# A change to a kernel

A Trainium2 kernel in raw Bass. Each change is traced through the code before it is run; then its result is given, and at the end why.

## The inputs

From the reference program:

~~~python
kernel_name = 'mk_hybrid_d1_jaxref_r8_1a0f43'
~~~

The reference program's inputs, by name, type and shape:

~~~text
L0_attn_a_x: float32 [2, 1024, 256]
L0_attn_a_Wq: float32 [256, 256]
L0_attn_a_Wk: float32 [256, 256]
L0_attn_a_Wv: float32 [256, 256]
L0_attn_a_Wo: float32 [256, 256]
L0_attn_b_attn_norm_w: float32 [256]
L0_attn_b_Wq: float32 [256, 256]
L0_attn_b_Wk: float32 [256, 256]
L0_attn_b_Wv: float32 [256, 256]
L0_attn_b_conv_q: float32 [256, 4]
L0_attn_b_conv_k: float32 [256, 4]
L0_attn_b_conv_v: float32 [256, 4]
L0_attn_b_Wbeta: float32 [32, 256]
L0_attn_b_out_norm_w: float32 [256]
L0_attn_b_Wout: float32 [256, 256]
L0_attn_b_mlp_norm_w: float32 [256]
L0_attn_b_Wgate: float32 [704, 256]
L0_attn_b_Wup: float32 [704, 256]
L0_attn_b_Wdown: float32 [256, 704]
L0_ffn_w_up_q: int32 [1024, 256]
L0_ffn_w_up_scale: float32 [1024, 4]
L0_ffn_b_up: float32 [1024]
L0_ffn_w_up_lora_a: float32 [256, 16]
L0_ffn_w_up_lora_b: float32 [16, 1024]
L0_ffn_w_down_q: int32 [256, 1024]
L0_ffn_w_down_scale: float32 [256, 16]
L0_ffn_b_down: float32 [256]
L0_ffn_w_down_lora_a: float32 [1024, 16]
L0_ffn_w_down_lora_b: float32 [16, 256]
~~~

## The kernel

This version passes the check below. Parts that the changes do not touch are left out, as marked.

~~~python
import concourse.bass as bass
from concourse import mybir
from contextlib import ExitStack
F32 = mybir.dt.float32
BF16 = mybir.dt.bfloat16
I32 = mybir.dt.int32
ACT = mybir.ActivationFunctionType
ALU = mybir.AluOpType
AX = mybir.AxisListType
B, T, D = 2, 1024, 256
H, DK = 32, 8
W = 128
NB = T // W
BT = B * W
KT = D // 128
HH = D // 128
HPH = H // HH
FF = 1024
FT = FF // 128
RANK = 16
QBLK = 64
INTER = 704
IT = (INTER + 127) // 128
TAPS = 4
C = 4
NC_ = W // C
VH = 2
VR = DK // VH
PAIRS_K = [(i, j) for j in range(C - 1) for i in range(j + 1, C)]
KV = DK + VR
PAIRS_Q = [(i, j) for i in range(C) for j in range(i + 1)]
NPK, NPQ = len(PAIRS_K), len(PAIRS_Q)
# ... lines 33 to 35 left out
SROWS = DK * len(PIECE_PAIRS)
MROW = SROWS
PADROW = SROWS + 3
BIG = 1e30
LOG_EXP_SET = "natural_log_exp_and_others"
SILU_SET = "silu_and_others"
LN_EPS, RMS_EPS, L2_MIN2 = 1e-5, 1e-6, 1e-24
HALF = FT // 2
SUB = 32
# ... lines 45 to 57 stand in the diff
    with ExitStack() as ctx:
        def sb(name, shape, dt=F32):
            return ctx.enter_context(nc.sbuf_tensor(name, shape, dt))
        def sem(name):
            return ctx.enter_context(nc.semaphore(name))
# ... lines 63 to 84 left out
        wdown_b = sb("wdown_b", [128, IT, D])
# ... lines 86 to 88 left out
        w_dn = sb("w_dn", [128, FT, D])
# ... lines 90 to 99 left out
        rstd = sb("rstd", [128, B])
# ... lines 101 to 113 left out
        hid_c = sb("hid_c", [128, HALF, BT])
        sqk = sb("sqk", [128, 2, HH * BT])
        conv = sb("conv", [128, 3, HH * BT])
# ... lines 117 to 119 left out
        q_stack = sb("q_stack", [128, RING, HPH, W], BF16)
# ... lines 121 to 125 left out
        m_rows = sb("m_rows", [3 * HPH, 2, W], BF16)
# ... lines 127 to 142 left out
        lane_buf = sb("lane_buf", [128, NC_ * VR * C * (DK + 1)])
# ... lines 144 to 146 left out
        state = sb("state", [128, NC_ + 1, VR, DK, C + 1])
        out_terms = lane_buf[:, 0:VR * W // 2 * (DK + C)].rearrange("p (v c i e) -> p v c i e", v=VR, i=C, e=DK + C)
# ... lines 149 to 151 left out
        gate = probs[:, 0].rearrange("p (i t) -> p i t", i=2)
        bank = [ctx.enter_context(nc.psum_tensor(f"bank{i}", [128, 512], F32)) for i in range(8)]
        score_bank = (bank[3], bank[4])
        late_bank = (bank[4], bank[7])
# ... lines 156 to 193 left out
        pieces_out = sem("pieces_out")
# ... lines 195 to 202 left out
        m_copied = sem("m_copied")
        m_in = [sem(f"m_in{r}") for r in range(RING)]
# ... lines 205 to 255 left out
        act_ready = sem("act_ready")
        mlp_done = sem("mlp_done")
# ... lines 258 to 264 stand in the diff
        inner = [(i, min(128, INTER - 128 * i)) for i in range(IT)]
        N_UNITS = B * H // 2
# ... lines 267 to 295 left out
        block = ctx.enter_context(nc.Block())
        def terms_of(engine, cs, steps=range(C)):
# ... lines 298 to 305 stand in the diff
                    u_l[:, cs].rearrange("p c v j -> p v c j"), ALU.mult)
            return last
        def x2(n):
# ... lines 309 to 318 stand in the diff
            return (n * NG + g) // RING + 1
        @block.sync
        def _(sp):
            def load_x(n):
                if n >= 2:
                    sp.wait_ge(turned, n * 3 - 3)
                sp.dma_start(x_next, x_v[n:n + 1].rearrange("n p b d -> (n p) b d")).then_inc(x_loaded, 16)
            def load_residual(n):
                sp.wait_ge(x_used, n + 1)
                sp.dma_start(x_in[:], x_v[n:n + 1].rearrange("n p b d -> (n p) b d")).then_inc(x_again, 16)
            def load_stacks(n, g):
                b, hh = divmod(g, HH)
                r = slot(n, g)
                sp.dma_start(q_stack[MROW:MROW + 3, r], a["zero_rows"]).then_inc(stacks_in[r], 16)
# ... lines 333 to 344 left out
            def load_pad(n, r):
                sp.dma_start(k_stack[PADROW:PADROW + 1, r],
                             a["pad_row"][:, n * W:(n + 2) * W].rearrange("a (o t) -> a o t", o=1)
                             .broadcast_to([1, HPH, 2 * W])).then_inc(pad_in[r], 16)
            def next_stacks(n, g):
                sp.wait_ge(scores2, (n * NG + g - RING + 1) * UPG)
# ... lines 351 to 353 left out
            def pieces_to_dram(n):
                sp.wait_ge(piece3, n * 2 + 2)
                for p in range(3):
                    sp.dma_start(q_pieces[n, p].rearrange("h b p t -> p (h b) t"),
                                 pieces[:, 0, p, :].rearrange("p (a t) -> p a t", t=W)).then_inc(pieces_out, 16)
# ... lines 359 to 364 stand in the diff
                             o_l.rearrange("p v c i -> p (v c i)")).then_inc(o_out, 16)
            def outputs_in(n):
                sp.wait_ge(o_out, n * 16 + 16)
                for hh in range(HH):
                    sp.dma_start(o_t[:, hh], lane_o[:, hh].rearrange("b p t -> p b t")).then_inc(o_in, 16)
            def to_lanes_dma(n, after_c):
# ... lines 371 to 375 left out
                sp.wait_ge(silu_ready, n * 3 + 3)
                out(2, lane_v)
                sp.wait_ge(unit_ready, n * 2 + 1)
# ... lines 379 to 382 left out
                if after_c:
                    sp.wait_ge(wout_done, n)
                def into(src, dst):
                    sp.dma_start(dst[:].rearrange("p k t -> p (k t)"),
                                 src.rearrange("b hh (h o d) t -> (b hh h) o (d t)", o=1, d=DK)
                                 .broadcast_to([B * H, VH, DK * W])).then_inc(lanes_in, 16)
                into(lane_k, k_l)
                sp.dma_start(v_l.rearrange("p k t -> p (k t)"),
                             lane_v.rearrange("b hh (h v) t -> (b hh h) (v t)", v=VR)).then_inc(lanes_in, 16)
                into(lane_q, q_l)
            def body(t, scan=True, tail=True, following=True, front=True):
# ... lines 394 to 396 left out
                if front:
# ... lines 398 to 410 stand in the diff
                    to_lanes_dma(n, scan)
                if tail:
                    sp.wait_ge(out_ready, t)
                    sp.dma_start(out_v[t - 1:t].rearrange("n p b d -> (n p) b d"), x2(t - 1)
                                 ).then_inc(out_stored, 16)
            for dst, src in early:
                sp.dma_start(dst, src).then_inc(early_in, 16)
            load_x(0)
            for dst, src in consts:
                sp.dma_start(dst, src).then_inc(consts_in, 16)
            sp.wait_ge(zeroed, 1)
            for p in range(3):
                sp.dma_start(k_pieces[0, p, :, :, :, 0].rearrange("h b p t -> p (h b) t"),
                             q_stack[:, 0, 0:HH * B, :]).then_inc(pad_out, 16)
            for dst, src in plain:
                sp.dma_start(dst, src).then_inc(weights_in, 16)
            for i, m in inner:
                sp.dma_start(wdown_b[0:m, i, :], a["wdown_b"][128 * i:128 * i + m, :]).then_inc(weights_in, 16)
            load_residual(0)
            pieces_to_dram(0)
            sp.wait_ge(pieces_out, 144)
            sp.wait_ge(pad_out, 48)
            sp.wait_ge(stack_init, 2)
            for g in range(RING):
                load_stacks(0, g)
# ... lines 436 to 441 stand in the diff
                body(t)
            body(NB - 2, front=False)
            body(NB - 1, following=False, front=False)
            body(NB, scan=False, following=False, front=False)
            sp.wait_ge(out_stored, 16 * NB)
        @block.gpsimd
        def _(pool):
            pool.memset(q_stack[:], 0.0).then_inc(zeroed, 1)
# ... lines 450 to 455 left out
            pool.memset(state[:, NC_], 0.0).then_inc(zeroed, 1)
# ... lines 457 to 472 left out
            def residual(n):
                pool.wait_ge(y_ready, n + 1)
                pool.tensor_tensor(x2(n), x2(n), z(n), ALU.add).then_inc(xy_ready, 1)
# ... lines 476 to 480 left out
            def pair_rows(n):
                pool.wait_ge(pairs_copied, n + 1)
                at = NPK
                for i in range(C):
                    last = pool.tensor_copy(mm_[:, i, 0:i + 1, :], pair_l[:, at:at + i + 1, :])
                    at += i + 1
# ... lines 487 to 507 stand in the diff
            for t in range(1, NB - 1):
                body(t)
            body(NB - 1, following=False)
            body(NB, scan=False, following=False)
        @block.scalar
        def _(act):
            nc.scalar.preload_act_table_set(LOG_EXP_SET)
            act.dma_start(qk_staged, a["wqkv_a"][:, 0:2 * D].rearrange("(k p) n -> p k n", p=128)).then_inc(early_in, 16)
# ... lines 516 to 539 left out
            def norm_next(n):
                act.wait_ge(vars_next, n + 1)
                rsqrt(rstd[:], mv[:, :, 1], lnv[:], 0, 1.0).then_inc(rstd_next, 1)
# ... lines 543 to 551 left out
            def turn_c(n, k):
                act.wait_ge(turned_c, n * 2 + k)
                act.copy(feat_c[:].rearrange("p k b t -> p (k b t)"), bank[7][:]).then_inc(feat_c_ready, 1)
# ... lines 555 to 566 left out
            def values_out(n):
                act.wait_ge(qkv_done, n * 3 + 3)
                for b in range(B):
                    last = act.copy(v_ext[:, b, 1, :, 0:DK],
                                    bank[6][:, b * D:(b + 1) * D].rearrange("p (h d) -> p h d", d=DK))
                last.then_inc(v_done, 1)
            def max_rows(n, g):
                act.wait_ge(m_turned, n * NG + g + 1)
# ... lines 575 to 584 stand in the diff
                               scale=float(DK) ** -0.5).then_inc(exp_done, 1)
            def out_rows(n, g):
                act.wait_ge(pv_done, n * NG + g + 1)
# ... lines 588 to 601 stand in the diff
                        if u == NEXT_AT["queries"]:
                            piece_first(n + 1, 0, after_p)
                        if u == NEXT_AT["keys"]:
                            piece_first(n + 1, 1, after_p)
                        for s in range(2):
                            if u == NEXT_AT["second"] + s:
                                piece_second(n + 1, s)
                            if u == NEXT_AT["third"] + s:
# ... lines 610 to 622 stand in the diff
                act.wait_ge(hid_done, n * FT + i + 1)
                act.activation(hid[:, i, :], bank[1 + i % 2][:, 0:BT], ACT.Relu,
                               bias=b_up[:, i:i + 1]).then_inc(hid_ready, 1)
            def norms_z(n):
# ... lines 627 to 630 left out
                rsqrt(rstd[:], lnv[:], lnt[:], 1, 1.0 / D).then_inc(sq_rstd, 1)
# ... lines 632 to 644 left out
            def silu_twice(n, s):
                act.wait_ge(conv_ready, n * 3 + s + 1)
                done(act.activation(conv[:, s], conv[:, s], ACT.Silu))
                act.activation(conv[:, s], conv[:, s], ACT.Silu).then_inc(silu_ready, 1)
                if s < 2:
                    act.wait_ge(silu_ready, n * 3 + s + 1)
                    act.activation(sqk[:, s], conv[:, s], ACT.Square).then_inc(sq_ready, 1)
            def l2_norms(n):
                for s in range(2):
                    act.wait_ge(ss_done, n * 2 + s + 1)
                    done(act.activation(sqk[:, s], bank[1 + s][:], ACT.Relu, bias=eps[:, 2:3]))
                    done(act.activation(sqk[:, s], sqk[:, s], ACT.Ln, bias=eps[:, 3:4]))
                    act.activation(sqk[:, s], sqk[:, s], ACT.Exp, scale=-0.5).then_inc(rn_ready, 1)
            def pairs_out(n):
                act.wait_ge(pairs_done, n + 1)
                act.copy(pair_l.rearrange("p a c -> p (a c)"), bank[6][:]).then_inc(pairs_copied, 1)
            def output_squares(n):
                act.wait_ge(o_in, n * 32 + 32)
                act.activation(o_n, o_t, ACT.Square).then_inc(osq_ready, 1)
            def output_rstd(n):
                act.wait_ge(oss_done, n + 1)
                rsqrt(rs_o[:], bank[6][:, 0:BT], rs_o[:], 1, 1.0 / D).then_inc(ors_ready, 1)
            def y_stats(n):
                act.wait_ge(y_ready, n + 1)
                for b in range(B):
                    done(act.activation(sq[:], z(n)[:, b], ACT.Square, accum_out=lnv_y[:, b:b + 1]))
                rsqrt(rstd_y[:], lnv_y[:], lnt_y[:], 1, 1.0 / D).then_inc(rstd_y_ready, 1)
            def y_scale(n):
                act.wait_ge(rstd_y_ready, n + 1)
                act.wait_ge(o_turned, min(n + 3, NB) * NG)
                for b in range(B):
                    last = act.activation(tok_c[:, b], z(n)[:, b], ACT.Copy, scale=rstd_y[:, b:b + 1])
                last.then_inc(tok_c_ready, 1)
            def gate_of(n, i):
                m = inner[i][1]
                act.wait_ge(gu_done, n * IT + i + 1)
                if i >= 2:
                    act.wait_ge(act_ready, n * IT + i - 1)
                act.activation(gate[0:m, i % 2], late_bank[i % 2][0:m, 0:BT], ACT.Silu).then_inc(gate_ready, 1)
            def norm_c(n):
                act.wait_ge(var_c_ready, n + 1)
# ... lines 686 to 709 stand in the diff
                    gate_of(s, 2)
# ... lines 711 to 720 left out
                if following:
                    norms_z(n)
                    turn_a(n, 3)
# ... lines 724 to 731 stand in the diff
                    raw_of(n, 2)
                    if scan:
# ... lines 734 to 762 stand in the diff
            for k in range(KT):
                last = act.copy(wqkv_a[:, k, 0:2 * D].rearrange("p (a d h) -> p a d h", d=DK, h=HPH),
                                qk_staged[:, k].rearrange("p (a h d) -> p a d h", d=DK, h=HPH))
# ... lines 766 to 775 left out
            values_out(0)
# ... lines 777 to 782 stand in the diff
            for t in range(1, NB - 2):
                body(t)
            body(NB - 2, front=False)
            body(NB - 1, following=False, front=False)
            body(NB, scan=False, following=False, front=False)
        MAX_AT = {}
# ... lines 789 to 797 stand in the diff
            def mark(ins):
# ... lines 799 to 824 left out
            def norm_next_vars(n):
                dve.wait_ge(x_loaded, n * 16 + 16)
                variance(x_next, stats, mv, vars_next)
            def norm_next_apply(n):
                subtract_scale(x_next, tok_next, mv, rstd, rstd_next, n + 1).then_inc(tok_next_ready, 1)
# ... lines 830 to 835 left out
            def max_piece(n, g, step, before):
# ... lines 837 to 848 left out
            def max_pieces(n, g):
                before = None
                for step in range(4):
                    before = max_piece(n, g, step, before)
# ... lines 853 to 912 left out
            def products(n, hh):
# ... lines 914 to 917 left out
                at = 0
# ... lines 919 to 929 left out
            def til_first(n):
                dve.wait_ge(lanes_in, n * 48 + 48)
                dve.wait_ge(beta_ready, n + 1)
                for src, width, lo in ((k_l, DK, 0), (v_l, VR, DK)):
                    last = dve.scalar_tensor_tensor(
                        out=til[:, :, :, lo:lo + width].rearrange("p c i k -> p k (c i)"), in0=src[:], scalar=-1.0,
                        in1=beta_l[:].rearrange("p (o t) -> p o t", o=1).broadcast_to([128, width, W]),
                        op0=ALU.mult, op1=ALU.mult)
                mark(last)
            def pair_scale(n):
                dve.wait_ge(pairs_copied, n + 1)
                bc = beta_l[:].rearrange("p (c i) -> p i c", i=C)
                at = 0
                for j in range(C - 1):
                    m = C - 1 - j
                    last = dve.scalar_tensor_tensor(out=pair_l[:, at:at + m, :], in0=pair_l[:, at:at + m, :], scalar=-1.0,
                                                    in1=bc[:, j + 1:C], op0=ALU.mult, op1=ALU.mult)
                    at += m
                mark(last)
                done(dve.tensor_copy(state[:, 0, :, :, C], state[:, NC_, :, :, C]))
            def til_column(n, j):
                m = C - 1 - j
                at = PAIRS_K.index((j + 1, j))
                g = pair_l[:, at:at + m, :].rearrange("p i (c o) -> p c i o", o=1).broadcast_to([128, NC_, m, KV])
                done(dve.tensor_tensor(tmp_til[:, :, 0:m], g, til[:, :, j:j + 1].broadcast_to([128, NC_, m, KV]), ALU.mult))
                last = dve.tensor_tensor(til[:, :, j + 1:C], til[:, :, j + 1:C], tmp_til[:, :, 0:m], ALU.add)
                if j == C - 2:
                    mark(last)
                    dve.wait_ge(vstep, steps)
                    dve.nop().then_inc(tm_ready, 1)
                else:
                    done(last)
# ... lines 962 to 968 stand in the diff
                        max_unit(n + dn, u)
                if at in OUT_AT:
                    out_scale(n, OUT_AT[at])
                return before
            def scan(n, lo, hi, following, front):
# ... lines 974 to 978 left out
                for c in range(lo, hi):
                    at = mark(dve.tensor_tensor(
# ... lines 981 to 986 left out
                    at = mark(dve.tensor_reduce(u_l[:, c], first[:, c], AX.X, ALU.add))
# ... lines 988 to 990 left out
                    at = mark(dve.tensor_tensor(
# ... lines 992 to 997 left out
                    at = mark(dve.tensor_reduce(state[:, c + 1, :, :, C], state[:, c], AX.X, ALU.add))
# ... lines 999 to 1004 left out
            def reduce_terms(half):
                cs = slice(half * NC_ // 2, (half + 1) * NC_ // 2)
# ... lines 1007 to 1015 left out
            def second_sums(before):
                dve.wait_ge(vstep, before)
                reduce_terms(1).then_inc(o_ready, 1)
            def output_norm(n):
                dve.wait_ge(ors_ready, n + 1)
                dve.wait_ge(oss_done, n + 1)
                for hh in range(HH):
                    last = dve.scalar_tensor_tensor(out=o_n[:, hh].rearrange("p b t -> p (b t)"),
                                                    in0=o_t[:, hh].rearrange("p b t -> p (b t)"), scalar=-1.0,
                                                    in1=rs_o[:], op0=ALU.mult, op1=ALU.mult)
                last.then_inc(on_ready, 1)
            def y_of(n):
                dve.wait_ge(wout_done, n + 1)
                dve.tensor_tensor(flat2(z(n)), bank[6][:], flat2(z(n)), ALU.add).then_inc(y_ready, 1)
# ... lines 1030 to 1038 stand in the diff
                dve.wait_ge(xy_ready, n + 1)
                done(dve.tensor_tensor(flat2(x2(n)), bank[5][:], flat2(x2(n)), ALU.add))
                variance(x2(n), stats_c, mv_c, var_c_ready)
            def third_apply(n):
                subtract_scale(x2(n), tok_c, mv_c, rstd_c, rstd_c_ready, n + 1).then_inc(tok_c_ready, 1)
            def result(n):
                dve.wait_ge(ffn_c_done, n + 1)
                dve.wait_ge(x3b_ready, n + 1)
                dve.tensor_tensor(flat2(x2(n)), bank[5][:], flat2(x2(n)), ALU.add).then_inc(out_ready, 1)
            def body(t, has_scan=True, tail=True, following=True, front=True):
# ... lines 1049 to 1064 stand in the diff
                    other = None
# ... lines 1066 to 1072 stand in the diff
                    out_scale(n, 3)
                    dve.wait_ge(o_scaled, n * 4 + 4)
# ... lines 1075 to 1093 left out
                if has_scan:
                    step = first_sums(t)
                if tail:
                    act_of(s, 2)
                for i in range(C):
                    if has_scan:
                        step = second_terms(i, step)
# ... lines 1101 to 1110 left out
                    z_of(n)
                if front:
# ... lines 1113 to 1139 stand in the diff
            dve.nop().then_inc(x_used, 1)
            dve.wait_ge(early_in, 16 * (len(early) + 2))
            norm_next_vars(0)
            dve.tensor_scalar(nidentb[:], ident[:], -1.0, None, ALU.mult).then_inc(nident_ready, 1)
            norm_next_apply(0)
# ... lines 1145 to 1147 left out
            dve.tensor_scalar(q_stack[:], q_stack[:], stack_cols[:, 0:1], None, ALU.add).then_inc(stack_init, 1)
# ... lines 1149 to 1168 left out
            dve.wait_ge(weights_in, 16 * (len(plain) + IT))
            for k in range(KT):
                for w, i in ((wqkv_b[:, k], 0), (wbeta[:, k], 0), (wout_b[:, k], 1), (wgu[:, k], 2)):
                    last = dve.tensor_scalar(w, w, norm_w[:, i, k:k + 1], None, ALU.mult)
            last.then_inc(weights_scaled, 1)
            for g in range(DONE_EARLY):
# ... lines 1175 to 1180 stand in the diff
            for t in range(1, NB - 2):
                body(t)
            body(NB - 2, front=False)
# ... lines 1184 to 1186 left out
        def _(pe):
            f = feat[:].rearrange("p k b t -> p k (b t)")
            fc = feat_c[:].rearrange("p k b t -> p k (b t)")
            def turn(src, dst_bank):
                for k in range(KT):
                    for b in range(B):
                        at = (k * B + b) * W
                        last = pe.transpose(dst_bank[:, at:at + W], src[:, b, k * 128:(k + 1) * 128], ident[:])
                return last
            def turn_a(n, k):
                pe.wait_ge(tok_ready, n * 3 + k)
                turn(tok, bank[0]).then_inc(turned, 1)
                pe.wait_ge(feat_ready, n * 3 + k)
            def turn_next(n):
                pe.wait_ge(tok_next_ready, n + 1)
                turn(tok_next, bank[7]).then_inc(turned_next, 1)
            def turn_c(n, k):
                pe.wait_ge(tok_c_ready, n * 2 + k)
                turn(tok_c, bank[7]).then_inc(turned_c, 1)
            def to_tokens(dst, src, w, tiles):
                for b in range(B):
                    for k, m in tiles:
# ... lines 1209 to 1220 stand in the diff
                    pe.wait_ge(feat_next, n + 1)
                    if n >= 2:
                        pe.wait_ge(pairs_copied, n - 1)
                for hh in range(HH):
                    for k in range(KT):
                        last = pe.matmul(bank[6 + s][:, hh * BT:(hh + 1) * BT],
                                         wqkv_a[:, k, s * D + hh * 128:s * D + (hh + 1) * 128],
                                         fc[:, k], start=(hh == 0 and k == 0), stop=(k == KT - 1),
                                         skip_group_check=True)
                last.then_inc(qkv_done, 1)
            def leave_out(n, s, j, piece, rest):
                pe.wait_ge(piece, n * 2 + s + 1)
                pe.matmul(bank[6 + s][:], nidentb[:], pieces[:, s, j], start=False, stop=True,
                          skip_group_check=True).then_inc(rest, 1)
# ... lines 1235 to 1266 left out
            def turn_max(n, g):
                pe.wait_ge(mpieces_ready, n * NG + g + 1)
                if n or g:
                    pe.wait_ge(m_copied, n * NG + g)
                if g == DONE_EARLY and n + 1 < NB:
                    pe.wait_ge(piece3, n * 2 + 4)
                pe.transpose(max_bank[0:3 * HPH, 0:W], mpieces[:, g].rearrange("p j h -> p (j h)"),
                             identb[:]).then_inc(m_turned, 1)
            def scores(n, u):
                g, v = divmod(u, UPG)
                r = slot(n, g)
                if u == 0 and n:
                    pe.wait_ge(raw_ready, n * 3)
                if v == 0:
                    pe.wait_ge(m_in[r], turns(n, g) * 48)
                if u >= 2 or n:
                    pe.wait_ge(exp_done, n * N_UNITS + u - 1)
                pb = score_bank[u % 2]
                pe.matmul(pb[:], identb[:], tri_mask[:].rearrange("p (o t) -> p o t", o=1)
                          .broadcast_to([128, 2, 2 * W]), start=True, stop=False, skip_group_check=True)
                for hp in range(2):
                    for kb in range(2):
                        at = (hp * 2 + kb) * W
                        last = pe.matmul(pb[:, at:at + W], k_stack[:, r, 2 * v + hp, kb * W:(kb + 1) * W],
                                         q_stack[:, r, 2 * v + hp, :], start=False, stop=True,
                                         skip_group_check=True)
                last.then_inc(scores2, 1)
            def values(n, u):
                g, v = divmod(u, UPG)
                pe.wait_ge(exp_done, n * N_UNITS + u + 1)
                if v == 0 and g:
                    pe.wait_ge(o_copied, n * NG + g)
# ... lines 1299 to 1307 left out
            def turn_out(n, g):
                pe.wait_ge(o_copied, n * NG + g + 1)
                if g:
                    pe.wait_ge(o_scaled, n * NG + g)
# ... lines 1312 to 1314 left out
            def attention(n, after_p, front):
                pe.wait_ge(v_done, n + 1)
                for u in range(N_UNITS + 1):
                    dn, *vs = PASS1.get(u, (2,))
                    if dn == 0 or dn == 1 and front:
                        for v in vs:
# ... lines 1321 to 1328 stand in the diff
                        if u == NEXT_AT["queries"]:
                            queries_keys(n + 1, 0)
                        if u == NEXT_AT["keys"]:
                            queries_keys(n + 1, 1)
                        for s in range(2):
                            if u == NEXT_AT["second"] - 1 + s:
                                leave_out(n + 1, s, 0, piece1, rest1)
                            if u == NEXT_AT["third"] - 1 + s:
# ... lines 1337 to 1342 stand in the diff
                        values(n, u - 1)
# ... lines 1344 to 1353 left out
                turn(tok, bank[0]).then_inc(turned, 1)
# ... lines 1355 to 1361 stand in the diff
                    pe.wait_ge(max_done, (n + 1) * N_UNITS + 2 * UPG)
# ... lines 1363 to 1366 left out
            def ffn_up(n, i):
                if i >= 2:
                    pe.wait_ge(hid_ready, n * FT + i - 1)
                for k in range(KT):
                    last = pe.matmul(bank[1 + i % 2][:, 0:BT], w_up[:, k, i * 128:(i + 1) * 128],
                                     f[:, k], start=(k == 0), stop=(k == KT - 1))
                last.then_inc(hid_done, 1)
# ... lines 1374 to 1380 stand in the diff
                    for k in range(KT):
                        last = pe.matmul(bank[4][b * H * VH:(b + 1) * H * VH, 0:W], wbeta[:, k, :], feat[:, k, b, :],
                                         start=(k == 0), stop=(k == KT - 1))
                last.then_inc(projb_done, 1)
# ... lines 1385 to 1394 left out
            def square_sums(n):
                for s in range(2):
                    pe.wait_ge(raw_ready, n * 3 + s + 1)
                    pe.wait_ge(sq_ready, n * 2 + s + 1)
                    pe.matmul(bank[1 + s][:], head_sum[:], sqk[:, s], start=True, stop=True).then_inc(ss_done, 1)
            def pairs(n):
                if n:
                    pe.wait_ge(y_ready, n)
                for hh in range(HH):
                    pe.wait_ge(prod_ready, n * HH + hh + 1)
                    for b in range(B):
                        g = b * HH + hh
                        last = pe.matmul(bank[6][:], to_lanes[:, g], prodk[:, hh, b].rearrange("p a c -> p (a c)"),
                                         start=(hh == 0 and b == 0), stop=(hh == HH - 1 and b == B - 1))
                last.then_inc(pairs_done, 1)
# ... lines 1410 to 1417 left out
            def output_product(n):
                pe.wait_ge(on_ready, n + 1)
                pe.wait_ge(ors_ready, n + 1)
                to_tokens(bank[6], o_n.rearrange("p k b t -> p k (b t)"), wout_b,
                          [(k, 128) for k in range(KT)]).then_inc(wout_done, 1)
            def gate_up(n, i):
# ... lines 1424 to 1426 left out
                if i >= 2:
                    pe.wait_ge(act_ready, n * IT + i - 1)
                for g in range(2):
                    for k in range(KT):
                        last = pe.matmul(late_bank[i % 2][0:m, g * BT:(g + 1) * BT],
                                         wgu[:, k, g * INTER + 128 * i:g * INTER + 128 * i + m],
                                         fc[:, k], start=(k == 0), stop=(k == KT - 1))
# ... lines 1434 to 1440 stand in the diff
                        pe.wait_ge(feat_c_ready, n * 2 + 2)
                        if following:
                            pe.wait_ge(beta_exp, n + 3)
                    if i >= 2:
                        pe.wait_ge(hid_c_ready, n * FT + i - 1)
                    for k in range(KT):
# ... lines 1447 to 1463 stand in the diff
                    for i in range(3):
# ... lines 1465 to 1475 left out
                    ffn_down(n)
# ... lines 1477 to 1505 stand in the diff
            pe.wait_ge(early_in, 16 * (len(early) + 2))
# ... lines 1507 to 1603 left out
~~~

## The check

Each version is built for the chip and then run in the instruction-level simulator with its race detector on. The run must end, and the outputs must be finite and agree with the reference within bounds. A version can fail by a data race, a semaphore race, a deadlock, NaN or inf, wrong values, a read of memory that it has not written, or a refusal by the build. The simulator fills memory that was never written with NaN and refuses most reads of bytes that still belong to an earlier tile.

## Change 1, to the kernel above

~~~diff
--- before.py
+++ after.py
@@ -45,13 +45,13 @@
 SPAN = W + SUB
 VE = DK + 1
 RING = 3
-BEGIN = 8
-PASS1 = {14: (0, 0, 1), 15: (0, 2, 3), 16: (0, 4, 5), 17: (0, 6, 7)}
-PASS1.update({25 + v: (1, v) for v in range(8)})
+BEGIN = 5
+PASS1 = {13: (0, 0, 1), 14: (0, 2, 3), 15: (0, 4, 5), 16: (0, 6, 7)}
+PASS1.update({20 + v: (1, v) for v in range(8)})
 DONE_EARLY = 3
-NEXT_AT = {"rstd": 3, "turn": 6, "queries": 8, "keys": 9, "second": 11, "third": 13}
-PAIRS_AT = 4
-TURN_AT = 20
+NEXT_AT = {"turn": 1, "queries": 3, "keys": 4, "second": 6, "third": 8}
+TURN_AT = 19
+TURN_NEXT_AT = 30
 UPG = HPH // 2
 NG = B * HH
 def layer_program(nc, a):
@@ -258,7 +258,6 @@
         x3b_ready = sem("x3b_ready")
         hid_c_done = sem("hid_c_done")
         hid_c_ready = sem("hid_c_ready")
-        ffn_c_half = sem("ffn_c_half")
         ffn_c_done = sem("ffn_c_done")
         out_ready = sem("out_ready")
         out_stored = sem("out_stored")
@@ -298,8 +297,13 @@
             qc = q_l[:].rearrange("p k (c i) -> p i c k", i=C)
             n_c = cs.stop - cs.start
             for i in steps:
-                for v in range(VR):
-                    engine.tensor_tensor(out_terms[:, v, :, i, 0:DK], state[:, cs, v, :, C], qc[:, i, cs, :], ALU.mult)
+                if engine is nc.vector:
+                    engine.tensor_tensor(out_terms[:, :, :, i, 0:DK],
+                                         state[:, cs, :, :, C].rearrange("p c v k -> p v c k"),
+                                         qc[:, i:i + 1, cs, :].broadcast_to([128, VR, n_c, DK]), ALU.mult)
+                else:
+                    for v in range(VR):
+                        engine.tensor_tensor(out_terms[:, v, :, i, 0:DK], state[:, cs, v, :, C], qc[:, i, cs, :], ALU.mult)
                 last = engine.tensor_tensor(
                     out_terms[:, :, :, i, DK:DK + C],
                     mm_[:, i, :, cs].rearrange("p j (o c) -> p o c j", o=1).broadcast_to([128, VR, n_c, C]),
@@ -309,10 +313,13 @@
             return x2_ring[:, n % 3]
         def z(n):
             return z_ring[:, n % 2]
-        def inner_tile(m, i):
+        def late_tile(n, m, i):
             if i < HALF:
                 return hid_c[0:m, i]
-            return conv[0:m, 2, (i - HALF) * BT:(i - HALF + 1) * BT]
+            at = (i - HALF) * BT
+            if n < NB - 2:
+                return lane_buf[0:m, VR * W // 2 * (DK + C) + at:VR * W // 2 * (DK + C) + at + BT]
+            return conv[0:m, 1:3].rearrange("p s t -> p (s t)")[:, at:at + BT]
         def slot(n, g):
             return (n * NG + g) % RING
         def turns(n, g):
@@ -359,6 +366,11 @@
                     for late in range(2):
                         sp.dma_start(k_pieces[n + late, p, :, :, :, 1 - late].rearrange("h b p t -> p (h b) t"),
                                      pieces[:, 1, p, :].rearrange("p (a t) -> p a t", t=W)).then_inc(pieces_out, 16)
+            def load_max(n, g):
+                sp.wait_ge(m_copied, n * NG + g + 1)
+                for j in range(3):
+                    sp.dma_start(q_stack[MROW + j:MROW + j + 1, slot(n, g)], m_rows[j * HPH:(j + 1) * HPH, g % 2, :]
+                                 ).then_inc(m_in[slot(n, g)], 16)
             def outputs_out(n):
                 sp.wait_ge(o_ready, n + 1)
                 sp.dma_start(lane_o.rearrange("b hh (h v) t -> (b hh h) (v t)", v=VR),
@@ -398,13 +410,19 @@
                     pieces_to_dram(n + 1)
                     sp.wait_ge(pieces_out, n * 144 + 288)
                     next_stacks(n + 1, 0)
+                if following:
+                    load_max(n, 3)
+                if front:
                     next_stacks(n + 1, 1)
+                    load_max(n + 1, 0)
                     next_stacks(n + 1, 2)
+                    load_max(n + 1, 1)
                 if scan:
                     outputs_out(t)
                     outputs_in(t)
                 if front:
                     load_residual(n + 1)
+                    load_max(n + 1, 2)
                 if n + 2 < NB:
                     load_x(n + 2)
                 if following:
@@ -436,6 +454,8 @@
                 load_pad(0, g)
             sp.wait_ge(tok_next_ready, 1)
             load_x(1)
+            for g in range(DONE_EARLY):
+                load_max(0, g)
             body(-1, scan=False, tail=False)
             body(0, tail=False)
             for t in range(1, NB - 2):
@@ -487,21 +507,26 @@
                 last.then_inc(pairs_kept, 1)
             def values_til(n):
                 pool.wait_ge(tm_ready, n + 1)
+                if n >= 2:
+                    pool.wait_ge(ffn_c_done, n - 1)
                 pool.tensor_copy(first[:, :, :, :, DK], til[:, :, :, DK:KV].rearrange("p c i v -> p c v i")
                                  ).then_inc(til_ready, 1)
             def body(t, scan=True, tail=True, following=True):
                 nonlocal steps
                 steps = 0
                 if scan:
-                    pair_rows(t)
-                    values_til(t)
                     first_terms(t)
                 if following:
                     ffn_bias(t + 1)
+                if scan and following:
+                    residual(t)
                 if tail:
                     ffn_bias_c(t - 1)
-                if scan:
+                if scan and not following:
                     residual(t)
+                if following:
+                    pair_rows(t + 1)
+                    values_til(t + 1)
                 pool.sem_clear(gstep)
             body(-1, scan=False, tail=False)
             body(0, tail=False)
@@ -575,10 +600,6 @@
                 if n * NG + g >= 2:
                     act.wait_ge(m_in[slot(n, g - 2)], turns(n, g - 2) * 48)
                 act.copy(m_rows[:, g % 2], max_bank[0:3 * HPH, 0:W]).then_inc(m_copied, 1)
-                act.wait_ge(m_copied, n * NG + g + 1)
-                for j in range(3):
-                    act.dma_start(q_stack[MROW + j:MROW + j + 1, slot(n, g)], m_rows[j * HPH:(j + 1) * HPH, g % 2, :]
-                                  ).then_inc(m_in[slot(n, g)], 16)
             def exp_of(n, u):
                 act.wait_ge(scores2, n * N_UNITS + u + 1)
                 act.activation(probs[:, u % 2], score_bank[u % 2][:], ACT.Exp,
@@ -588,14 +609,9 @@
                 if g:
                     act.wait_ge(o_turned, n * NG + g)
                 act.copy(o_rows, bank[5][:]).then_inc(o_copied, 1)
-            def attention(n, after_p, front):
+            def attention(n, after_p, tail, front):
                 for u in range(N_UNITS):
                     exp_of(n, u)
-                    if front:
-                        if u == NEXT_AT["rstd"]:
-                            norm_next(n + 1)
-                    if u == PAIRS_AT and after_p:
-                        pairs_out(n - 1)
                     if front:
                         if u == NEXT_AT["turn"]:
                             turn_next(n + 1)
@@ -610,13 +626,16 @@
                                 piece_third(n + 1, s)
                     if u == TURN_AT:
                         max_rows(n, 3)
+                    if u == TURN_NEXT_AT and front:
+                        max_rows(n + 1, 0)
                     if u and u % UPG == 0:
                         out_rows(n, u // UPG - 1)
                 out_rows(n, NG - 1)
                 done(act.copy(v_ext[:, :, 0, :, 0:DK], v_ext[:, :, 1, :, 0:DK]))
+                if tail:
+                    y_scale(n - 2)
                 turn_a(n, 1)
                 if front:
-                    max_rows(n + 1, 0)
                     values_out(n + 1)
                     max_rows(n + 1, 1)
             def relu_a(n, i):
@@ -686,24 +705,21 @@
                 rsqrt(rstd_c[:], mv_c[:, :, 1], lnv_c[:], 0, 1.0).then_inc(rstd_c_ready, 1)
             def relu_c(n, i):
                 act.wait_ge(hid_c_done, n * FT + i + 1)
-                if i == HALF:
-                    act.wait_ge(ffn_c_half, n + 1)
-                act.activation(hid_c[:, i % HALF, :], late_bank[i % 2][:, 0:BT], ACT.Relu,
+                act.activation(late_tile(n, 128, i), late_bank[i % 2][:, 0:BT], ACT.Relu,
                                bias=b_up[:, i:i + 1]).then_inc(hid_c_ready, 1)
             def body(t, scan=True, tail=True, following=True, front=True):
                 nonlocal steps
                 steps = 0
                 n, s = t + 1, t - 1
                 if following:
-                    attention(n, scan, front)
-                elif scan:
-                    pairs_out(t)
-                if tail:
-                    y_scale(s)
+                    attention(n, scan, tail, front)
+                if tail:
+                    if not following:
+                        y_scale(s)
+                    turn_c(s, 1)
                 if following:
                     norm_a(n, 1)
                 if tail:
-                    turn_c(s, 1)
                     nc.scalar.preload_act_table_set(SILU_SET)
                     gate_of(s, 0)
                     gate_of(s, 1)
@@ -724,8 +740,6 @@
                     beta_exp_of(n)
                     raw_of(n, 0)
                     raw_of(n, 1)
-                if tail:
-                    norm_c(s)
                 if front:
                     max_rows(n + 1, 2)
                 if following:
@@ -734,29 +748,26 @@
                         output_squares(t)
                         output_rstd(t)
                     nc.scalar.preload_act_table_set(SILU_SET)
+                    for i in range(3):
+                        silu_twice(n, i)
+                    nc.scalar.preload_act_table_set(LOG_EXP_SET)
+                if tail:
+                    norm_c(s)
+                if following:
+                    l2_norms(n)
+                    if scan:
+                        y_stats(t)
                 if tail:
                     turn_c(s, 2)
-                if following:
-                    silu_twice(n, 0)
-                if tail:
-                    relu_c(s, 0)
-                    relu_c(s, 1)
-                if following:
-                    silu_twice(n, 1)
-                if tail:
-                    relu_c(s, 2)
-                    relu_c(s, 3)
-                if following:
-                    silu_twice(n, 2)
-                    nc.scalar.preload_act_table_set(LOG_EXP_SET)
-                    l2_norms(n)
-                if tail:
-                    for i in range(HALF, FT):
+                    for i in range(FT):
                         relu_c(s, i)
-                if scan:
-                    if not following:
-                        output_squares(t)
-                        output_rstd(t)
+                if n + 2 < NB:
+                    norm_next(n + 2)
+                if following:
+                    pairs_out(n)
+                if scan and not following:
+                    output_squares(t)
+                    output_rstd(t)
                     y_stats(t)
                 act.sem_clear(astep)
             act.wait_ge(early_in, 16 * (len(early) + 2))
@@ -777,6 +788,7 @@
             act.wait_ge(weights_in, 16 * (len(plain) + IT))
             for g in range(DONE_EARLY):
                 max_rows(0, g)
+            norm_next(1)
             act.sem_clear(astep)
             body(-1, scan=False, tail=False)
             body(0, tail=False)
@@ -789,9 +801,10 @@
         for step, (dn, *vs) in PASS1.items():
             for at, v in enumerate(vs):
                 MAX_AT[4 * (step - BEGIN) + 1 + 2 * at] = (dn, v + (0 if dn else DONE_EARLY * UPG))
-        PIECES_AT = {4 * (18 - BEGIN) + k: (0, 3, k) for k in range(4)}
+        PIECES_AT = {4 * (17 - BEGIN) + k: (0, 3, k) for k in range(4)}
+        PIECES_AT.update({4 * (28 - BEGIN) + k: (1, 0, k) for k in range(4)})
         OUT_AT = {4 * (step - BEGIN) + 2: g for g, step in enumerate((11, 19, 27))}
-        CUTS = N_UNITS + 1 - BEGIN, 28, 29, NC_
+        CUTS = N_UNITS + 1 - BEGIN, 30, 31, NC_
         @block.vector
         def _(dve):
             steps = 0
@@ -962,7 +975,8 @@
             def between(n, at, before, front):
                 if at in PIECES_AT:
                     dn, g, step = PIECES_AT[at]
-                    before = max_piece(n + dn, g, step, before)
+                    if front or not dn:
+                        before = max_piece(n + dn, g, step, before)
                 if at in MAX_AT:
                     dn, u = MAX_AT[at]
                     if front or not dn:
@@ -1030,9 +1044,7 @@
             def act_of(n, i):
                 m = inner[i][1]
                 dve.wait_ge(gate_ready, n * IT + i + 1)
-                if i == HALF and n + 3 < NB:
-                    dve.wait_ge(pieces_out, n * 144 + 576)
-                dve.tensor_tensor(inner_tile(m, i), late_bank[i % 2][0:m, BT:2 * BT], gate[0:m, i % 2],
+                dve.tensor_tensor(late_tile(n, m, i), late_bank[i % 2][0:m, BT:2 * BT], gate[0:m, i % 2],
                                   ALU.mult).then_inc(act_ready, 1)
             def third_residual(n):
                 dve.wait_ge(mlp_done, n + 1)
@@ -1049,16 +1061,6 @@
                 nonlocal steps
                 steps = 0
                 n, s = t + 1, t - 1
-                if front:
-                    norm_next_vars(n + 1)
-                if has_scan:
-                    til_first(t)
-                if front:
-                    norm_next_apply(n + 1)
-                if has_scan:
-                    pair_scale(t)
-                    for j in range(C - 1):
-                        til_column(t, j)
                 if has_scan:
                     scan(t, 0, CUTS[0], following, front)
                 else:
@@ -1066,7 +1068,6 @@
                     for at in range(4 * CUTS[0] if following else 0):
                         other = between(n, at, other, front)
                 if front:
-                    max_pieces(n + 1, 0)
                     for u in range(UPG, UPG + 4):
                         max_unit(n + 1, u)
                 if following:
@@ -1113,27 +1114,36 @@
                     for u in range(2 * UPG + 2, 3 * UPG):
                         max_unit(n + 1, u)
                     max_pieces(n + 1, 2)
-                if tail:
-                    third_residual(s)
                 if following:
                     beta_of(n)
                     convolve(n, 0, front)
-                if tail:
-                    third_apply(s)
-                if following:
                     convolve(n, 1, front)
                     if has_scan:
                         output_norm(t)
                     convolve(n, 2, front)
                     keep_taps()
+                if tail:
+                    third_residual(s)
                 if has_scan:
                     if not following:
                         output_norm(t)
                     y_of(t)
+                if tail:
+                    third_apply(s)
                 if following:
                     units(n)
                     products(n, 0)
                     products(n, 1)
+                if n + 2 < NB:
+                    norm_next_vars(n + 2)
+                if following:
+                    til_first(n)
+                if n + 2 < NB:
+                    norm_next_apply(n + 2)
+                if following:
+                    pair_scale(n)
+                    for j in range(C - 1):
+                        til_column(n, j)
                 if tail:
                     result(s)
                 dve.sem_clear(vstep)
@@ -1175,6 +1185,8 @@
                 for u in range(g * UPG, (g + 1) * UPG):
                     max_unit(0, u)
                 max_pieces(0, g)
+            norm_next_vars(1)
+            norm_next_apply(1)
             dve.sem_clear(vstep)
             body(-1, has_scan=False, tail=False)
             body(0, tail=False)
@@ -1209,12 +1221,11 @@
                         last = pe.matmul(dst[:, b * D:(b + 1) * D], src[0:m, k, b * W:(b + 1) * W],
                                          w[0:m, k, :], start=(k == 0), stop=(k == tiles[-1][0]))
                 return last
-            def to_tokens_c(w, tile, tiles, final):
+            def to_tokens_c(n, w, tiles):
                 for b in range(B):
                     for k, m in tiles:
-                        last = pe.matmul(bank[5][:, b * D:(b + 1) * D], tile(m, k)[:, b * W:(b + 1) * W],
-                                         w[0:m, k, :], start=(b == 0 and k == 0), stop=(k == final),
-                                         skip_group_check=True)
+                        last = pe.matmul(bank[5][:, b * D:(b + 1) * D], late_tile(n, m, k)[:, b * W:(b + 1) * W],
+                                         w[0:m, k, :], start=(k == 0), stop=(k == tiles[-1][0]))
                 return last
             def queries_keys(n, s):
                 if s == 0:
@@ -1321,8 +1332,6 @@
                             scores_max(n + dn, v + (0 if dn else DONE_EARLY * UPG))
                     if u < N_UNITS:
                         scores(n, u)
-                    if u == PAIRS_AT and after_p:
-                        pairs(n - 1)
                     if front:
                         if u == NEXT_AT["turn"]:
                             turn_next(n + 1)
@@ -1337,6 +1346,8 @@
                                 leave_out(n + 1, s, 1, piece2, rest2)
                     if u == TURN_AT:
                         turn_max(n, 3)
+                    if u == TURN_NEXT_AT and front:
+                        turn_max(n + 1, 0)
                     if u == 1 and n >= 3:
                         pe.wait_ge(out_ready, n - 2)
                     if u:
@@ -1355,7 +1366,6 @@
                 if front:
                     for v in range(UPG + 6, 2 * UPG):
                         scores_max(n + 1, v)
-                    turn_max(n + 1, 0)
                     values_in(n + 1, 0)
                 pe.wait_ge(feat_ready, n * 3 + 1)
                 if front:
@@ -1374,7 +1384,9 @@
             def ffn_down(n):
                 pe.wait_ge(hid_ready, n * FT + FT)
                 to_tokens(bank[3], hid, w_dn, [(k, 128) for k in range(FT)]).then_inc(ffn_done, 1)
-            def beta_in(n, front):
+            def beta_in(n, tail, front):
+                if tail:
+                    pe.wait_ge(act_ready, (n - 1) * IT)
                 if front:
                     pe.wait_ge(max_done, (n + 1) * N_UNITS + DONE_EARLY * UPG)
                 for b in range(B):
@@ -1434,7 +1446,7 @@
                 last.then_inc(gu_done, 1)
             def mlp_down(n):
                 pe.wait_ge(act_ready, n * IT + IT)
-                to_tokens_c(wdown_b, inner_tile, inner, IT - 1).then_inc(mlp_done, 1)
+                to_tokens_c(n, wdown_b, inner).then_inc(mlp_done, 1)
             def ffn_c_up(n, lo, hi, following):
                 for i in range(lo, hi):
                     if i == 0:
@@ -1447,17 +1459,13 @@
                         last = pe.matmul(late_bank[i % 2][:, 0:BT], w_up[:, k, i * 128:(i + 1) * 128],
                                          fc[:, k], start=(k == 0), stop=(k == KT - 1))
                     last.then_inc(hid_c_done, 1)
-            def ffn_c_down(n, half):
-                pe.wait_ge(hid_c_ready, n * FT + (half + 1) * HALF)
-                to_tokens_c(w_dn, lambda m, k: hid_c[0:m, k % HALF],
-                            [(k, 128) for k in range(half * HALF, (half + 1) * HALF)], FT - 1
-                            ).then_inc((ffn_c_half, ffn_c_done)[half], 1)
+            def ffn_c_down(n):
+                pe.wait_ge(hid_c_ready, n * FT + FT)
+                to_tokens_c(n, w_dn, [(k, 128) for k in range(FT)]).then_inc(ffn_c_done, 1)
             def body(t, scan=True, tail=True, following=True, front=True):
                 n, s = t + 1, t - 1
                 if following:
                     attention(n, scan, front)
-                elif scan:
-                    pairs(t)
                 if tail:
                     pe.wait_ge(m_copied, min(n * NG + NG + 2 if front else n * NG + NG, NB * NG))
                     turn_c(s, 1)
@@ -1477,29 +1485,27 @@
                 if front:
                     for v in range(2 * UPG, DONE_EARLY * UPG):
                         scores_max(n + 1, v)
-                if tail:
-                    mlp_down(s)
                 if following:
                     turn_a(n, 3)
-                    beta_in(n, front)
+                    beta_in(n, tail, front)
                     delta_in(n, front)
                     if scan:
                         output_sums(t, front)
                 if tail:
+                    mlp_down(s)
+                if following:
+                    if scan:
+                        output_product(t)
+                    square_sums(n)
+                if tail:
                     if front:
                         pe.wait_ge(m_copied, (n + 1) * NG + DONE_EARLY)
                     turn_c(s, 2)
-                    ffn_c_up(s, 0, HALF, following)
-                if following and scan:
-                    output_product(t)
-                if tail:
-                    ffn_c_up(s, HALF, HALF + 2, following)
-                if following:
-                    square_sums(n)
-                if tail:
-                    ffn_c_down(s, 0)
-                    ffn_c_up(s, HALF + 2, FT, following)
-                    ffn_c_down(s, 1)
+                    ffn_c_up(s, 0, FT, following)
+                if following:
+                    pairs(n)
+                if tail:
+                    ffn_c_down(s)
                 if scan and not following:
                     output_sums(t, front)
                     output_product(t)
~~~

### Trace

1. Diff by hunk.
- Constants: `BEGIN` 8→5, `PASS1` one step earlier for group 3 and five earlier for the next block, new `NEXT_AT`, and `TURN_NEXT_AT = 30`.
- Semaphores: `ffn_c_half` goes.
- `terms_of`: one Vector op replaces the loop over `v`.
- `late_tile` replaces `inner_tile`; it uses `hid_c`, then `lane_buf` above `out_terms`, or `conv[1:3]` for late n.
- sync: the `m_rows` DMAs move from scalar into `load_max`.
- gpsimd: `pair_rows` and `values_til` run one block ahead, with a `ffn_c_done` wait; `residual` moves.
- scalar: `y_scale`, `norm_c`, `norm_next`, `pairs_out`, `y_stats` and the relus are reordered.
- vector: the `til` work and next norm go to the end of `body`; `third_residual` and `third_apply` move later.
- tensor: `pairs` moves to the end, `mlp_down` later, `beta_in` gains a wait, and `ffn_c_down` is one call on bank 5.

2. Sizes of `late_tile`. VR=4, NC_=32, C=4, DK=8, so `lane_buf` has 32·4·4·9 = 4608 floats. `out_terms` covers 4·64·12 = 3072. Tiles i=4..7 start at 3072+0..768 and end at 4096. `conv[1:3]` gives 2·512 = 1024 floats, which is four tiles of 256. Both fit.

3. Can `values_til` overwrite a late tile still being read? In body(t), n=t+1 and s=n-2. `pool.wait_ge(ffn_c_done, n - 1)` counts s+1 completions, so block s has been consumed. At t=1 that is value 1, at t=6 value 6. The next scan follows `result(s)`, which waits on `ffn_c_done`. The region is ordered.

4. The Vector term operands are `[128, 4, 16, 8]`: three free dims for output, state and the broadcast `qc[:, i:i+1, cs, :]`. The adjacent passing op already uses the shape `[128, VR, n_c, C]`, with the same number of dims. All operands are in SBUF, and the values equal those of the old loop.

5. `load_max`. Could its row write precede the zero rows of `load_stacks`? `m_copied` for a group follows its `max_rows`, which follows `turn_max` and the maxima of scores read from that loaded slot. Each turn adds 3·16 = 48, matching `turns(...) * 48`. `load_max(n,3)` needs scalar step u=19, and `next_stacks(n+1,1)` needs 24 units of scores; neither needs a later sync instruction. For `m_rows[:, g % 2]`, `max_rows(n+1,0)` waits for the load of (n,2), issued in the earlier body.

6. Early group 0. Maxima of n+1 sit at `at` = 4·(15..22)+1, the last at 89; its pieces are at 92..95; `CUTS[0]` = 33−5 = 28 gives 112 slots, so they are inside the loop. `turn_max(n+1,0)` at u=30 therefore finds its producer, and `turn_max` itself waits for `m_copied` of (n,3).

7. Bank 6. `queries_keys(n+1,0)` waits `pairs_copied >= n`, which is `pairs_out(n-1)` of the previous body. `pairs(n)` waits `y_ready >= n`, given by `y_of(n-1)` in the same body, before `products(n)` on vector. Bank 4: the new wait `act_ready >= (n-1)*IT` equals (s+1)·6, the count that `mlp_down(s)` used to supply.

8. Following bodies, queue orders after the attention. Tensor: `output_sums(t)`, `mlp_down(s)`, `output_product(t)`, `square_sums(n)`, `turn_c(s,2)`, `ffn_c_up`, `pairs(n)`, `ffn_c_down(s)`. Vector: `output_norm(t)`, `third_residual(s)`, `y_of(t)`, `third_apply(s)`, `units`. Here `output_sums` and `output_product` precede `turn_c(s,2)`, so `y_of(t)` can be met before `third_apply(s)`. Scalar has `output_rstd`, then `norm_c`, then `turn_c(s,2)`, consistent with both. No cycle in a middle body such as t=3.

9. The last scanning body is t = NB−1 = 7, with `following=False`, n=8, s=6. Does its order keep the same property?
Vector runs `third_residual(6)`, then `if not following: output_norm(t)`, then `y_of(7)`, and only then `third_apply(6)`.
Tensor's printed order is `mlp_down(6)`, `turn_c(6, 2)`, `ffn_c_up(6, 0, FT, False)`, `ffn_c_down(6)`, then under `if scan and not following:` `output_sums(7)` and `output_product(7)`.

10. Values for t=7. `output_norm(7)` begins with `dve.wait_ge(ors_ready, n + 1)`, so 8. The eighth increment comes from `output_rstd(7)`, after `act.wait_ge(oss_done, n + 1)`; the sums in bank 6 come from tensor's `output_sums(7)`. That call stands behind `turn_c(6,2)`, whose first line is `pe.wait_ge(tok_c_ready, n * 2 + k)` = 14.
`tok_c_ready` gets one increment from each `y_scale` and each `third_apply`. By then `y_scale(0..6)` gives 7 and `third_apply(0..5)` gives 6, total 13. The fourteenth is `third_apply(6)`, behind `output_norm(7)` on the vector queue. `y_scale(7)` belongs to body(8) and cannot fill in.

11. Is there any escape by scalar? Scalar in body(7) runs `norm_c(6)`, then `turn_c(6,2)` with `act.wait_ge(turned_c, 14)`, the eight relus, and only afterwards `output_squares(7)` and `output_rstd(7)`. It is itself blocked behind `third_apply(6)`, a second edge of the same cycle. The old vector code ran `third_apply(s)` before the non-following `output_norm(t)`, which closed this. The waits are monotone and deterministic, so no schedule avoids the stop.

12. Other moves, briefly. `norm_next_apply(n+2)` follows `til_first(n)`, so the later `piece_first` chain still follows `lanes_in`. `load_x(n+2)` waits `turned >= 3n+3`, after the previous body's apply. `residual(t)` before `ffn_bias_c(s)` needs only `y_of(t)`, which stands before `third_apply(s)` on vector. Aliases of `tmp_til` and the waits inside `products` are left out, so nothing is claimed of them.

13. Weighing. The accesses traced through bodies −1 to 6 are ordered as far as printed. Body(7) holds a certain cycle: vector waits for `ors_ready` 8, scalar for `turned_c` 14, tensor for `tok_c_ready` 14, which only vector's later `third_apply(6)` supplies. The forecast is a hang in the second-to-last body.

Verdict before the run: it deadlocks (chance of passing: 3 in 100).

### Result

The version deadlocked.

~~~text
DeadlockException: Deadlock detected!
simulate(): machine quiescent with 56 timeline(s) still parked — deadlock:
  core 0 I-1101: parked on SemWait { wait: SyncWait { sync_type: semaphore, id: 200, ant_name: Some("tok_c_ready"), wait_mode: sem_ge_imm, wait_value: Some(14), wait_reg: None }, receive_overhead_ns: 35 }
  core 0 I-15274: parked on SemWait { wait: SyncWait { sync_type: semaphore, id: 200, ant_name: Some("tok_c_ready"), wait_mode: sem_ge_imm, wait_value: Some(14), wait_reg: None }, receive_overhead_ns: 29 }
[cut]
~~~

## Trying a fix

Step 10 found this: `tok_c_ready` 14 is tensor's wait in `turn_c(6, 2)`; the message, cut after two parked waits, names it. Vector's moved `third_apply(6)` must precede `output_norm(7)` where `following` is false; middle bodies need no new order.

~~~diff
--- before.py
+++ after.py
@@ -1125,9 +1125,11 @@
                 if tail:
                     third_residual(s)
+                    if not following:
+                        third_apply(s)
                 if has_scan:
                     if not following:
                         output_norm(t)
                     y_of(t)
-                if tail:
+                if tail and following:
                     third_apply(s)
                 if following:
~~~

`third_apply(6)` needs `rstd_c_ready` 7 from `norm_c(6)`, ahead of scalar's `turn_c(6, 2)`, so it can supply the fourteenth `tok_c_ready`. Tensor and scalar then reach `output_sums(7)` and `output_rstd(7)`. No increment or byte is added. Body 8 keeps its order. The risk is a fault in bodies 7 and 8 that the stop hid, such as an alias or a wait in left-out lines; it is judged small. Chance of passing: 84 in 100.

The patched version passed the check.

The pass confirms that running `third_apply(6)` ahead of `output_norm(7)` removes the stop; the patched version was not run on a chip. The patch cures the cycle and restores, in the last scanning body, the vector order of `third_apply(6)` ahead of `output_norm(7)` that stood there before the change. Middle bodies keep the new order. Alternatively, tensor's `output_sums` and `output_product` and scalar's `output_squares` and `output_rstd` could move ahead of `turn_c(s, 2)` there; that is not proven.

## Why change 1 failed

The rule comes from the code: each engine's queue passes its waits in order, so an increment queued behind a wait cannot help to meet it. Before the change, `third_apply(s)` stood ahead of the non-following `output_norm(t)`. A chip would hang too (not run); the Trainium skill's page "Debugging Trainium Hangs" names unsatisfiable semaphore waits as a cause of hangs.

The trace in hindsight. The forecast was right. Steps 9 and 10 decided it, with the vector order of the last scanning body and the count of increments. Step 11 correctly adds the second edge, through scalar. The result does not settle each of the other moves alone, but the patched version keeps the early group 0, the `lane_buf` tiles and the `values_til` wait, so the check accepts them together. Step 12 leaves the `tmp_til` alias and the waits inside `products` open, since those lines are left out.

To carry over. When work is reordered across engine queues under flags, list each engine's order separately for the bodies where a flag is false, and count the increments available at each wait there. An order that is consistent in the middle bodies can close a cycle in the last ones.
